# A change to a kernel

A Trainium2 kernel in raw Bass. Each change is traced through the code before it is run; then its result is given, and at the end why.

## The inputs

From the reference program:

~~~python
kernel_name = 'mk_xattn_ffn_d1_seqx_r8_e52e14'
~~~

The reference program's inputs, by name, type and shape:

~~~text
x: float32 [32, 56, 128]
ctx_1024: float32 [32, 1500, 128]
L0_xattn_Wq: float32 [128, 128]
L0_xattn_Wk: float32 [128, 128]
L0_xattn_Wv: float32 [128, 128]
L0_xattn_gru_wih: float32 [384, 128]
L0_xattn_gru_whh: float32 [384, 128]
L0_xattn_gru_bih: float32 [384]
L0_xattn_gru_bhh: float32 [384]
L0_xattn_slot_norm_w: float32 [128]
L0_xattn_input_norm_w: float32 [128]
L0_ffn_router_w: float32 [8, 128]
L0_ffn_w1: float32 [8, 512, 128]
L0_ffn_w2: float32 [8, 128, 512]
~~~

## The kernel

This version passes the check below. Parts that the changes do not touch are left out, as marked.

~~~python
from contextlib import ExitStack
import numpy as np
import concourse.bass as bass
from concourse import mybir
from concourse.alu_op_type import AluOpType as ALU
ACT = mybir.ActivationFunctionType
F32, F16 = mybir.dt.float32, mybir.dt.float16
AX_X = mybir.AxisListType.X
BATCH, SLOTS, D = 32, 56, 128
TOKENS = 1500
TP = 125
TPE = TP + 1
CHUNKS = TOKENS // TP
HALF = CHUNKS // 2
HI, LO = 0, 1
ITERS = 3
PAIR = 8
NPAIR = BATCH // PAIR
GROUP = 2
NG = PAIR // GROUP
GW = GROUP * SLOTS
PW = PAIR * SLOTS
ROWS = 2 * SLOTS
RT = PW // ROWS
STEPS = ITERS * PAIR
GSTEPS = ITERS * NG
RAW = 5
RAW_TILES = 3
STAGES = 4
BANK = 512
TILE_TURNS = 2 * BANK // D
CTILES = 2 * CHUNKS // TILE_TURNS
EXPERTS, HIDDEN = 8, 512
HC = HIDDEN // D
CH = EXPERTS * HC
DOWN_LAG = CTILES
HRING = 4
PADW = PW + D - ROWS
WTILES = EXPERTS
SCALE = float(D) ** -0.5
CTX_UP, QK_UP, ATTN_UP, W_UP = 64.0, 64.0, 2.0 ** 15, 64.0
EPS_RMS, EPS_ATTN, EPS_LN = 1e-6, 1e-6, 1e-5
DMA = 16
XDMA_ROWS = 112
def slot_attention_moe(nc, x, ctx, wq, wk, wv, wih, whh, bih, bhh, slot_w, input_w, router, w1, w2, out):
    with ExitStack() as stack:
        def sb(name, shape, dt=F32):
            return stack.enter_context(nc.sbuf_tensor(name, shape, dt))
        def psum(name, shape):
            return stack.enter_context(nc.psum_tensor(name, shape, F32))
        def sem(name):
            return stack.enter_context(nc.semaphore(name))
# ... lines 53 to 76 left out
        x_in = sb("x_in", [ROWS, RT, D])
        acc = sb("acc", [ROWS, RT, D])
# ... lines 79 to 83 left out
        ycols = sb("ycols", [128, PW])
# ... lines 85 to 89 left out
        router_t = sb("router_t", [128, EXPERTS])
# ... lines 91 to 106 left out
        ident = sb("ident", [128, 128])
# ... lines 108 to 124 left out
        score_ps = psum("score_ps", [128, 4, 512])
        upd_ps = psum("upd_ps", [128, 2, 512])
        gru_ps = psum("gru_ps", [128, 2, 512])
        Q_COLS, QT_COLS, SSQ_COL = slice(0, D), slice(D, D + GW), slice(D + GW, D + GW + 1)
        def router_bank(bank, start, cols):
            return gru_ps[0:ROWS, bank, PW + start:PW + start + cols]
# ... lines 131 to 150 left out
        den_scaled, inv_ready, r_ghn_ready = sem("den_scaled"), sem("inv_ready"), sem("r_ghn_ready")
        soft_ready, attn_hi_ready, attn_ready = sem("soft_ready"), sem("attn_hi_ready"), sem("attn_ready")
        upd_ready, upd_normed = sem("upd_ready"), sem("upd_normed")
        gates_mm, gates_tanh, npre_ready = sem("gates_mm"), sem("gates_tanh"), sem("npre_ready")
# ... lines 155 to 163 left out
        h_turned, x1_ready, var_ready, rstd_ready = sem("h_turned"), sem("x1_ready"), sem("var_ready"), sem("rstd_ready")
        zeros_ready, pads_filled = sem("zeros_ready"), sem("pads_filled")
        y_hi_ready, y_split = sem("y_hi_ready"), sem("y_split")
        wtile_hi = sem("wtile_hi")
        w2_hi_ready, w2_lo_ready = sem("w2_hi_ready"), sem("w2_lo_ready")
        normed_ready, normed_turned, cols_ready = sem("normed_ready"), sem("normed_turned"), sem("cols_ready")
        logits_ready, router_shift, router_exp = sem("logits_ready"), sem("router_shift"), sem("router_exp")
# ... lines 171 to 173 left out
        LN_PER = 3
        LNT_PER = 2 * RT
        assert NG == RT and GW == ROWS
        def ln_tile(t):
            return RT + t + 1
        def tile_done_at(n):
            t, rest = divmod(n - LAG - GROUP - 1, GROUP)
            t -= GSTEPS - NG
            return t if 0 <= t < RT and rest == 0 else None
        def nth(i, per, n):
            return i * per + n
        def wait(eng, semaphore, value):
            eng.wait_ge(semaphore, value)
        def wait_reuse(eng, semaphore, i, per, n):
            if n >= 1:
                eng.wait_ge(semaphore, nth(i, per, n))
        class Chain:
            def __init__(self, eng, semaphore):
                self.eng, self.semaphore, self.base, self.count = eng, semaphore, 0, 0
            def enter(self, base):
                self.base, self.count = base, 0
            def link(self, ins):
                self.count += 1
                ins.then_inc(self.semaphore, 1)
                self.eng.wait_ge(self.semaphore, self.base + self.count)
        PRODUCTS = ((HI, HI), (HI, LO), (LO, HI))
        LAST = GSTEPS - 1
        FIRST_TILES = (RT - 1) * ROWS
        def gate_bank(gs):
            return score_ps[:, 0] if gs == LAST else gru_ps[:, 0]
        LAG = 3
        PREP = PAIR + 2
        FIRST_WTILE = [0, 0, 0, 2, 4, 6, 9, 12, 15, 16, 16]
        def wtiles_at(k):
            return range(FIRST_WTILE[k], FIRST_WTILE[k + 1])
        EARLY = 2
        QUERIES_AT, TURN_Q_AT = 5 * HC + 1, 6 * HC + 3
        def early_at(n):
            b, rest = divmod(n - STEPS, GROUP)
            return b if 0 <= b < EARLY and rest == 0 else None
        ROUNDS = STEPS + LAG + 1
        def gates_at(n):
            gs, rest = divmod(n - LAG - 1, GROUP)
            return gs if 0 <= gs < GSTEPS and rest == 0 else None
        def slots_at(n):
            return gates_at(n - 1)
        def queries_at(n):
            m, rest = divmod(n + 2, GROUP)
            return m if rest == 0 and NG <= m < GSTEPS else None
        def up_home(n):
            return (score_ps if n % 4 < 2 else upd_ps)[:, n % 2, 0:PW]
        def cand_home(gs):
            return upd_ps[:, gs % 2, 2 * GW:3 * GW]
        def z_cand_home(gs):
            return upd_ps[:, gs % 2, 3 * GW:4 * GW]
        def squares(b):
            return ctx_cols[0:TP, b].rearrange("p h c d -> p (h c d)").bitcast(F32)\
                .rearrange("p (c d) -> p c d", c=CHUNKS)
        def cols_tile(b, t):
            flat = ctx_cols[:, b].rearrange("p h c d -> p (h c d)").bitcast(F32)
            return flat[:, t * BANK:(t + 1) * BANK]
        def raw_uses(b):
            return len(range(b % RAW, PAIR, RAW))
        def raw_home(j, b):
            r = b % RAW
            if r < RAW_TILES:
                return ctx_raw[:, r]
            if r == RAW_TILES:
                spare_home = attn[:, :, :, :, :].rearrange("p s h c k -> p (s h c k)").bitcast(F32)
            elif j == 0:
                spare_home = hidden[:, :, :, :].rearrange("p r h w -> p (r h w)").bitcast(F32)
            else:
                spare_home = early
            return spare_home[:, 0:CHUNKS * D].rearrange("p (c d) -> p c d", c=CHUNKS)
        def wait_ctx(eng, j, b):
            wait(eng, ctx_loaded[b % RAW], nth(j, 2 * DMA * raw_uses(b), 2 * DMA * (b // RAW + 1)))
# ... lines 250 to 253 left out
        def batch_of(i, b):
            return i * PAIR + b
        block = stack.enter_context(nc.Block())
        @block.sync
        def _(sp):
# ... lines 259 to 272 left out
            def turn_ctx(j, b):
                wait(sp, rows_ready, nth(j, PAIR, b + 1))
                sp.dma_start(ctx_cols[:, b].rearrange("p h c d -> p (h c) d"),
                             ctx_rows[:, b].rearrange("p h c d -> p (h c d)"), transpose=True)\
                    .then_inc(cols_turned[b], DMA)
            def rows_of(t, j):
                return t[j * PAIR:(j + 1) * PAIR].rearrange("(t b) k d -> (b k) t d", b=2)
# ... lines 280 to 299 left out
            def load_weights(t):
                if t >= STAGES:
                    sp.wait_ge(wtile_turned, t - STAGES + 1)
                if t < WTILES:
                    src = w1[t].rearrange("(c p) d -> p c d", p=128)
                else:
                    src = w2[t - WTILES].rearrange("d (c p) -> d c p", p=128)
                sp.dma_start(stage[:, t % STAGES], src).then_inc(stage_loaded[t % STAGES], DMA)
            for k in range(PAIR):
# ... lines 309 to 311 left out
                load_weights(2 * k + 1)
            def body(i, more):
                if more:
                    for b in range(RAW):
                        load_ctx(i + 1, b)
                    wait(sp, x1_ready, nth(i, RT, RT))
                    sp.dma_start(x_in[:], rows_of(x, i + 1)).then_inc(x_loaded, DMA)
                    for b in range(PAIR):
                        if b + RAW < PAIR:
                            load_ctx(i + 1, b + RAW)
                        turn_ctx(i + 1, b)
                wait(sp, mixed, nth(i, EXPERTS, EXPERTS))
                sp.dma_start(rows_of(out, i), acc[:]).then_inc(out_stored, DMA)
            for i in range(NPAIR):
                body(i, i < NPAIR - 1)
            sp.wait_ge(out_stored, DMA * (NPAIR + 1))
        @block.tensor
        def _(pe):
            def turn_ctx(j, b, t):
# ... lines 331 to 338 left out
                for k in range(TILE_TURNS):
                    part, c = divmod(TILE_TURNS * t + k, CHUNKS)
                    mm = pe.transpose(bank[:, k * D:(k + 1) * D], ctx_rows[:, b, part, c, :], ident16[:, :])
                mm.then_inc(ctx_turned, 1)
            def turn_normed(n):
                wait(pe, normed_ready, n)
                for t in range(RT):
                    mm = pe.transpose(gru_ps[:, 1, t * ROWS:(t + 1) * ROWS], normed[:, t, :],
                                      ident[0:ROWS, 0:ROWS])
                mm.then_inc(normed_turned, RT)
            def turn_slots(i, t):
                wait(pe, h_ready, nth(i, GSTEPS, GSTEPS - NG + t + 1))
                wait_reuse(pe, x1_ready, i, RT, t)
                pe.transpose(gru_ps[0:ROWS, 1, t * D:(t + 1) * D], h[:, t, :], ident[:, :]).then_inc(h_turned, 1)
            def turn_ffn_input(i, t):
                if t == 0:
                    wait(pe, shift_ready, nth(i, STEPS, STEPS))
                wait(pe, normed_ready, nth(i, LNT_PER, ln_tile(t)))
                home = score_ps[:, 2, 0:ROWS] if t == RT - 1 else score_ps[:, 3, t * ROWS:(t + 1) * ROWS]
                pe.transpose(home, normed[:, t, :], ident[0:ROWS, 0:ROWS]).then_inc(normed_turned, 1)
            def queries(i, m):
                g = m % NG
                wait(pe, h_squared, nth(i, GSTEPS, m + 1))
                wait_reuse(pe, qk_ready, i, GSTEPS, m)
                pe.matmul(gru_ps[0:GW, 1, SSQ_COL], h_sq[:, :], ones[:, 0:1], start=True, stop=True)
                pe.matmul(gru_ps[0:GW, 1, Q_COLS], h[:, g, :], wqk[:, :], start=True, stop=True).then_inc(q_mm, 1)
            def first_queries(i):
                wait(pe, h_squared, nth(i, GSTEPS, NG))
                for m in range(NG):
                    pe.matmul(gru_ps[0:GW, 0, m:m + 1], ycols[:, m * GW:(m + 1) * GW], ones[:, 0:1], start=True, stop=True)
                for m in range(NG):
                    mm = pe.matmul(gru_ps[0:GW, 1, m * D:(m + 1) * D], h[:, m, :], wqk[:, :], start=True, stop=True)
                mm.then_inc(q_mm, NG)
            def turn_first_q(i):
                wait(pe, q_ready, nth(i, GSTEPS, NG))
                for m in range(NG):
                    mm = pe.transpose(gru_ps[:, 0, m * GW:(m + 1) * GW], normed[:, m, :], ident[0:GW, 0:GW])
                mm.then_inc(q_turned, NG)
            def turn_q(i, m):
                wait(pe, q_ready, nth(i, GSTEPS, m + 1))
                pe.transpose(gru_ps[:, 1, QT_COLS], q_rows[:, :], ident[0:GW, 0:GW]).then_inc(q_turned, 1)
            def scores(i, s):
                b, g = s % PAIR, (s // GROUP) % NG
# ... lines 382 to 393 left out
                for c in range(CHUNKS):
                    o = (c % HALF) * SLOTS
                    for n, (cp, qp) in enumerate(PRODUCTS):
                        mm = pe.matmul(score_ps[:, 2 * (s % 2) + c // HALF, o:o + SLOTS], ctx_cols[:, b, cp, c, :],
                                       qk[:, g, qp, (b % GROUP) * SLOTS:(b % GROUP + 1) * SLOTS],
                                       start=(n == 0), stop=(n == 2))
                mm.then_inc(scores_ready, 1)
            def update_hi(i, s):
                b, gs = s % PAIR, s // GROUP
# ... lines 403 to 414 left out
            def update_lo(i, s):
                b, gs = s % PAIR, s // GROUP
                wait(pe, attn_ready, nth(i, STEPS, s + 1))
                o = (b % GROUP) * SLOTS
                for c in range(CHUNKS):
                    pe.matmul(upd_ps[:, gs % 2, o:o + SLOTS], ctx_rows[0:TPE, b, HI, c, :],
                              attn[0:TPE, s % 3, LO, c, :], start=False, stop=(c == CHUNKS - 1), skip_group_check=True)
                for c in range(CHUNKS):
                    mm = pe.matmul(upd_ps[:, gs % 2, GW + o:GW + o + SLOTS], ones16[0:TPE, :],
                                   attn[0:TPE, s % 3, LO, c, :], start=False, stop=(c == CHUNKS - 1),
                                   skip_group_check=True)
                mm.then_inc(upd_ready, 1)
            GATE_COLS = [slice(k * GW, (k + 1) * GW) for k in range(4)]
            def gates_of_slots(i, gs):
                if gs == LAST:
                    wait(pe, shift_ready, nth(i, STEPS, STEPS - 1))
                else:
                    wait_reuse(pe, npre_ready, i, GSTEPS, gs)
                for part in range(3):
                    cols = GATE_COLS[part if part < 2 else 3]
                    mm = pe.matmul(gate_bank(gs)[:, cols], wh_t[:, part * D:(part + 1) * D], h[:, gs % NG, :],
                                   start=(part == 0), stop=(part == 2), skip_group_check=True)
                mm.then_inc(last_ghn_mm if gs == LAST else ghn_mm, 1)
            def gates_of_updates(i, gs):
                wait(pe, upd_normed, nth(i, GSTEPS, gs + 1))
                if gs == LAST:
                    wait(pe, last_ghn_ready, nth(i, 1, 1))
                else:
                    wait(pe, ghn_ready, nth(i, LAST, gs + 1))
                for part in range(3):
                    mm = pe.matmul(gate_bank(gs)[:, GATE_COLS[part]], wx_t[:, part * D:(part + 1) * D], upd[:, :],
                                   start=False, stop=True, skip_group_check=True)
                mm.then_inc(gates_mm, 1)
            def up(i, n):
                e, c = divmod(n, HC)
                if i == NPAIR - 1:
                    wait_reuse(pe, hid_ready, 0, CH, n - 3)
                elif n > 3:
                    wait(pe, gelu_ready, nth(i, CH, n - 3))
                for k, (wp, yp) in enumerate(PRODUCTS):
                    mm = pe.matmul(up_home(n), w1_t[:, wp, e, c * D:(c + 1) * D], ycols16[:, yp, :],
                                   start=(k == 0), stop=(k == 2))
                mm.then_inc(up_ready, 1)
            def down(i, n):
                e, c = divmod(n, HC)
                wait(pe, gelu_ready, nth(i, CH, n + 1))
                if c == 0:
                    wait_reuse(pe, mixed, i, EXPERTS, e - 1)
                for t in range(RT):
                    mm = pe.matmul(score_ps[0:ROWS, 2 + e % 2, t * D:(t + 1) * D],
                                   hidden32[:, n % HRING, t * ROWS:(t + 1) * ROWS], w2_t[:, e, c * D:(c + 1) * D],
                                   start=(c == 0 and t == 0), stop=(c == HC - 1), skip_group_check=True)
                mm.then_inc(down_ready, 1)
            def last_down(i, n):
                e, c = divmod(n, HC)
# ... lines 470 to 474 left out
                for t in range(RT):
                    for k, (hp, wp) in enumerate(PRODUCTS):
                        mm = pe.matmul(score_ps[:, 2 + e % 2, t * D:(t + 1) * D],
                                       hidden[:, n % HRING, hp, t * ROWS:t * ROWS + D],
                                       w2_split[:, wp, e, c * D:(c + 1) * D], start=(c == 0 and t == 0 and k == 0),
                                       stop=(c == HC - 1 and k == 2), skip_group_check=True)
                mm.then_inc(down_ready, 1)
            pe.wait_ge(consts_ready, 1)
            pe.wait_ge(vec_loaded, 4 * DMA)
            pe.transpose(gru_ps[:, 0, 0:8], vec_raw[:, :], ident[0:8, 0:8]).then_inc(setup_mm, 1)
            pe.wait_ge(wq_loaded, DMA)
            pe.wait_ge(wk_loaded, DMA)
            pe.matmul(score_ps[:, 0, 0:D], wq_sb[:, :], wk_sb[:, :], start=True, stop=True).then_inc(setup_mm, 1)
            pe.wait_ge(gruw_loaded, 2 * DMA)
            for side in range(2):
                for g in range(3):
                    mm = pe.transpose(score_ps[:, 1 + side, g * D:(g + 1) * D], gru_raw[:, 3 * side + g, :], ident[:, :])
                mm.then_inc(setup_mm, 1)
            pe.wait_ge(router_loaded, DMA)
            pe.transpose(score_ps[:, 3, 0:EXPERTS], router_raw[:, :], ident[0:EXPERTS, 0:EXPERTS]).then_inc(setup_mm, 1)
            pe.wait_ge(wv_loaded, DMA)
            pe.wait_ge(setup_copied, 5)
            pe.matmul(score_ps[:, 0, 0:3 * D], wv_sb[:, :], wih_t[:, :], start=True, stop=True).then_inc(setup_mm, 1)
            pe.wait_ge(setup_copied, 6)
            pe.wait_ge(pads_filled, DMA)
            turn_normed(RT)
            for k in range(2, PREP):
                turn_ctx(0, k - 2, 0)
                turn_ctx(0, k - 2, 1)
                for t in wtiles_at(k):
# ... lines 505 to 507 left out
                    for c in range(HC):
                        mm = pe.transpose(score_ps[:, t % 4, c * D:(c + 1) * D], stage[:, t % STAGES, c, :], ident[:, :])
                    mm.then_inc(wtile_turned, 1)
                turn_ctx(0, k - 2, 2)
                if k == 3:
# ... lines 513 to 517 left out
            def body(i, more):
# ... lines 519 to 535 left out
                update_lo(i, STEPS - 4)
                gates_of_slots(i, LAST)
                gates_of_slots(i, LAST - 1)
                update_hi(i, STEPS - 3)
                update_lo(i, STEPS - 3)
                update_hi(i, STEPS - 2)
                update_hi(i, STEPS - 1)
                update_lo(i, STEPS - 2)
                turn_slots(i, 1)
                update_lo(i, STEPS - 1)
                gates_of_updates(i, LAST - 1)
                gates_of_updates(i, LAST)
                turn_ffn_input(i, 0)
                turn_slots(i, 2)
                turn_slots(i, 3)
                turn_ffn_input(i, 1)
                turn_ffn_input(i, 2)
                for t in range(RT):
                    if t == 0:
                        wait(pe, cols_ready, nth(i, LN_PER, 2))
                    if t == RT - 1:
                        turn_ffn_input(i, RT - 1)
                        wait(pe, cols_ready, nth(i, LN_PER, 3))
                    mm = pe.matmul(gru_ps[0:ROWS, 0, t * EXPERTS:(t + 1) * EXPERTS],
                                   ycols[:, t * ROWS:(t + 1) * ROWS], router_t[:, :], start=True, stop=True)
                mm.then_inc(logits_ready, 1)
                if i == 0:
                    pe.wait_ge(wtile_copied, 2 * WTILES)
                wait(pe, y_split, nth(i, 2, 2))
                for n in range(CH + DOWN_LAG):
                    if n < CH:
                        up(i, n)
                    if n >= DOWN_LAG and more:
                        down(i, n - DOWN_LAG)
                    elif n >= DOWN_LAG:
                        last_down(i, n - DOWN_LAG)
                    if more and n == 4 * HC + 2:
                        turn_normed(nth(i + 1, LNT_PER, RT))
                    if more and n == QUERIES_AT:
                        first_queries(i + 1)
                    if more and n == TURN_Q_AT:
                        turn_first_q(i + 1)
                if more:
                    scores(i + 1, 0)
                    wait(pe, mixed, nth(i, EXPERTS, EXPERTS))
            for i in range(NPAIR):
                body(i, i < NPAIR - 1)
        EXP_TANH = "exp_and_others"
        @block.scalar
        def _(act):
            def square_ctx(j, b):
                wait_ctx(act, j, b)
                nc.scalar.activation(squares(b), raw_home(j, b)[0:TP], ACT.Square, scale=1.0 / CTX_UP)\
                    .then_inc(squared, 1)
            def rows_hi(j, b):
                wait(act, ctx_scaled, nth(j, PAIR, b + 1))
                nc.scalar.copy(ctx_rows[0:TP, b, HI], raw_home(j, b)[0:TP]).then_inc(rows_hi_ready, 1)
            def copy_turned(j, b, t):
                wait(act, ctx_turned, nth(j, CTILES * PAIR, CTILES * b + t + 1))
                nc.scalar.copy(cols_tile(b, t), upd_ps[:, (CTILES * b + t) % 2, :]).then_inc(cols_by_act, 1)
            def copy_cols(dst, bank, n):
                wait(act, normed_turned, n)
                nc.scalar.copy(dst, bank[:, 0:PW]).then_inc(cols_ready, 1)
            def square_h(i, m):
                wait(act, h_ready, nth(i, GSTEPS, m - NG + 1))
                wait_reuse(act, q_mm, i, GSTEPS, m)
                nc.scalar.activation(h_sq[:, :], h[:, m % NG, :], ACT.Square).then_inc(h_squared, 1)
            def sum_of_squares(i, m):
                wait(act, q_mm, nth(i, GSTEPS, m + 1))
                nc.scalar.activation(h_ms[:, :], gru_ps[0:GW, 1, SSQ_COL], ACT.Identity, bias=h_eps[:, :], scale=1.0)\
                    .then_inc(h_ms_ready, 1)
            def scale_q(i, m):
                wait(act, h_rstd_ready, nth(i, GSTEPS, m + 1))
                nc.scalar.activation(q_rows[:, :], gru_ps[0:GW, 1, Q_COLS], ACT.Copy, scale=h_rstd[:, :])\
                    .then_inc(q_ready, 1)
            def qk_hi(i, m):
                wait(act, q_turned, nth(i, GSTEPS, m + 1))
                nc.scalar.activation(qk[:, m % NG, HI, :], gru_ps[:, 1, QT_COLS], ACT.Copy, scale=key_scale[:, :])\
                    .then_inc(qk_hi_ready, 1)
            def first_square_h(i):
                nc.scalar.activation(ycols[:, :], hflat, ACT.Square).then_inc(h_squared, NG)
            def first_sum_of_squares(i):
                wait(act, q_mm, nth(i, GSTEPS, NG))
                nc.scalar.activation(first_ms[:, :], gru_ps[0:GW, 0, 0:NG], ACT.Identity, bias=h_eps[:, :], scale=1.0)\
                    .then_inc(h_ms_ready, NG)
            def scale_first_q(i):
                wait(act, h_rstd_ready, nth(i, GSTEPS, NG))
                for m in range(NG):
                    ins = nc.scalar.activation(normed[:, m, :], gru_ps[0:GW, 1, m * D:(m + 1) * D], ACT.Copy,
                                               scale=first_rstd[:, m:m + 1])
                ins.then_inc(q_ready, NG)
            def first_qk_hi(i):
                wait(act, q_turned, nth(i, GSTEPS, NG))
                nc.scalar.activation(qk[:, :, HI, :], gru_ps[:, 0, 0:PW].rearrange("p (g w) -> p g w", g=NG), ACT.Copy,
                                     scale=key_scale[:, :]).then_inc(qk_hi_ready, NG)
# ... lines 631 to 660 left out
            def gate_tanh(i, gs):
                wait(act, gates_mm, nth(i, GSTEPS, gs + 1))
                wait_reuse(act, z_ready, i, GSTEPS, gs)
                for part in range(2):
                    nc.scalar.activation(gates[:, part * GW:(part + 1) * GW],
                                         gate_bank(gs)[:, part * GW:(part + 1) * GW], ACT.Tanh,
                                         bias=half_rz[:, part:part + 1], scale=0.5).then_inc(gates_tanh, 1)
            def gate_of_state(i, gs):
                wait(act, gates_tanh, nth(i, 2 * GSTEPS, 2 * gs + 2))
                wait_reuse(act, h_ready, i, GSTEPS, gs - 1)
                nc.scalar.activation(z_gate[:, gs % 2, :], gates[:, GW:2 * GW], ACT.Identity, bias=half_col[:, :],
                                     scale=0.5).then_inc(z_ready, 1)
            def candidate(i, gs):
                wait(act, npre_ready, nth(i, GSTEPS, gs + 1))
                nc.scalar.activation(cand_home(gs), npre[:, :], ACT.Tanh, bias=vec[:, 2:3]).then_inc(cand_ready, 1)
            def attn_hi(i, s):
                wait(act, soft_ready, nth(i, STEPS, s + 1))
                wait_reuse(act, upd_ready, i, STEPS, s - 2)
                nc.scalar.copy(attn[0:TP, s % 3, HI], soft[0:TP, s % 4]).then_inc(attn_hi_ready, 1)
            def halve_ghn(i, gs):
                if gs == LAST:
                    wait(act, last_ghn_mm, nth(i, 1, 1))
                else:
                    wait(act, ghn_mm, nth(i, LAST, gs + 1))
                nc.scalar.activation(gate_bank(gs)[:, 3 * GW:4 * GW], gate_bank(gs)[:, 3 * GW:4 * GW], ACT.Identity,
                                     bias=half_bhn[:, :], scale=0.5)\
                    .then_inc(last_ghn_ready if gs == LAST else ghn_ready, 1)
            def exponentials(i, n):
                wait(act, shift_ready, nth(i, STEPS, n + 1))
                nc.scalar.activation(soft[0:TP, n % 4], soft[0:TP, n % 4], ACT.Exp, scale=1.0 / QK_UP)\
                    .then_inc(exp_ready, 1)
            def body(i, more):
# ... lines 693 to 706 left out
                    if done is not None:
                        candidate(i, done)
                    exponentials(i, n)
                    if m is not None:
                        qk_hi(i, m)
                gate_tanh(i, LAST - 2)
                gate_of_state(i, LAST - 2)
                attn_hi(i, STEPS - 3)
                exponentials(i, STEPS - 1)
                halve_ghn(i, LAST)
                candidate(i, LAST - 2)
                halve_ghn(i, LAST - 1)
                if more:
                    square_ctx(i + 1, 0)
                attn_hi(i, STEPS - 2)
                attn_hi(i, STEPS - 1)
                if more:
                    square_ctx(i + 1, 1)
                gate_tanh(i, LAST - 1)
                gate_of_state(i, LAST - 1)
                candidate(i, LAST - 1)
                gate_tanh(i, LAST)
                gate_of_state(i, LAST)
                candidate(i, LAST)
                for n, (cols, bank) in enumerate(((slice(0, FIRST_TILES), score_ps[:, 3, 0:FIRST_TILES]),
                                                  (slice(FIRST_TILES, PW), score_ps[:, 2, 0:ROWS]))):
                    wait(act, normed_turned, nth(i, LNT_PER, ln_tile(RT - 2 + n)))
                    nc.scalar.copy(ycols[:, cols], bank).then_inc(cols_ready, 1)
                    nc.scalar.copy(ycols16[:, HI, cols], bank).then_inc(y_hi_ready, 1)
                wait(act, router_shift, nth(i, 1, 1))
                nc.scalar.activation(rs_e[:], rs_z[:], ACT.Exp).then_inc(router_exp, 1)
                act.preload_act_table(ACT.Gelu)
                def split_down_weights(e):
                    if e == 0:
                        wait(act, rows_ready, nth(NPAIR - 1, PAIR, PAIR))
                    nc.scalar.copy(w2_split[:, HI, e, :], w2_t[:, e, :]).then_inc(w2_hi_ready, 1)
                def hid_hi(n):
                    wait(act, gelu_ready, nth(i, CH, n + 1))
                    if n == 0:
                        wait(act, zeros_ready, 2)
                    wait_reuse(act, down_ready, i, CH, n - HRING + 1)
                    nc.scalar.copy(hidden[:, n % HRING, HI, 0:PW], up_home(n)).then_inc(hid_hi_ready, 1)
                for n in range(CH):
                    wait(act, up_ready, nth(i, CH, n + 1))
# ... lines 751 to 760 left out
                    if more:
# ... lines 762 to 769 left out
                        if n == QUERIES_AT - 1:
                            wait(act, cols_ready, nth(i + 1, LN_PER, 1))
                            first_square_h(i + 1)
                        if n == QUERIES_AT + 1:
# ... lines 774 to 785 left out
        def _(pool):
            chain = Chain(pool, pool_order)
            CTX_LINKS, LN_LINKS = 2, 1
            PRO = 4 + CTX_LINKS * PAIR + LN_LINKS
            PER = CTX_LINKS * PAIR + LN_LINKS + LN_LINKS * RT
            def root_ctx(j, b):
                r = b % 2
                wait(pool, ssq_ready, nth(j, PAIR, b + 1))
                chain.link(nc.gpsimd.tensor_tensor(ctx_ms[0:TP, r], ssq[0:TP, r], ssq_eps[0:TP, :], ALU.add))
                chain.link(nc.gpsimd.tensor_tensor(ctx_rstd[0:TP, r], ctx_ms[0:TP, r], mhalf[0:TP, :], ALU.pow))
            def multiply_ctx(j, b):
                rows = raw_home(j, b)[0:TP]
                nc.gpsimd.tensor_tensor(rows, rows, ctx_rstd[0:TP, b % 2].unsqueeze(2).to_broadcast([TP, CHUNKS, D]),
                                        ALU.mult).then_inc(ctx_scaled, 1)
            def scale_ctx(j, b):
                root_ctx(j, b)
                multiply_ctx(j, b)
            def rstd_rows(n):
                wait(pool, var_ready, n)
                chain.link(nc.gpsimd.tensor_tensor(row_var[:, :], mv[:, :, 1], var_eps[:, :], ALU.add))
                nc.gpsimd.tensor_tensor(row_rstd[:, :], row_var[:, :], mhalf[0:ROWS, 0:RT], ALU.pow)\
                    .then_inc(rstd_ready, RT)
            def rstd_tile(i, t):
                wait(pool, var_ready, nth(i, LNT_PER, ln_tile(t)))
                chain.link(nc.gpsimd.tensor_tensor(row_var[:, t:t + 1], mv[:, t, 1:2], var_eps[:, 0:1], ALU.add))
                nc.gpsimd.tensor_tensor(row_rstd[:, t:t + 1], row_var[:, t:t + 1], mhalf[0:ROWS, 0:1], ALU.pow)\
                    .then_inc(rstd_ready, 1)
            def rstd_h(i, m):
                wait(pool, h_ms_ready, nth(i, GSTEPS, m + 1))
                nc.gpsimd.tensor_tensor(h_rstd[:, :], h_ms[:, :], mhalf[0:GW, 0:1], ALU.pow).then_inc(h_rstd_ready, 1)
            def first_rstd_h(i):
                wait(pool, h_ms_ready, nth(i, GSTEPS, NG))
                nc.gpsimd.tensor_tensor(first_rstd[:, :], first_ms[:, :], mhalf[0:GW, 0:NG], ALU.pow)\
                    .then_inc(h_rstd_ready, NG)
# ... lines 820 to 839 left out
            def keep_slots(i, gs):
                wait(pool, z_ready, nth(i, GSTEPS, gs + 1))
                nc.gpsimd.tensor_tensor(zh[:, gs % 2, :], z_gate[:, gs % 2, :], h[:, gs % NG, :], ALU.mult)\
                    .then_inc(zh_ready, 1)
            def attn_lo(i, s):
                wait(pool, attn_hi_ready, nth(i, STEPS, s + 1))
                nc.gpsimd.tensor_tensor(attn[0:TP, s % 3, LO], soft[0:TP, s % 4], attn[0:TP, s % 3, HI],
                                        ALU.subtract).then_inc(attn_ready, 1)
# ... lines 848 to 892 left out
        def _(dve):
            chain = Chain(dve, dve_order)
            LN_LINKS, ROUTER_LINKS = 1, 17
            PRO = 2 + LN_LINKS
            PER = LN_LINKS + LN_LINKS * RT + ROUTER_LINKS
            def sum_squares(j, b):
                wait(dve, squared, nth(j, PAIR, b + 1))
                wait_reuse(dve, ctx_scaled, j, PAIR, b - 1)
                nc.vector.tensor_reduce(ssq[0:TP, b % 2], squares(b), AX_X, ALU.add).then_inc(ssq_ready, 1)
            def rows_lo(j, b):
                wait(dve, rows_hi_ready, nth(j, PAIR, b + 1))
                nc.vector.tensor_tensor(ctx_rows[0:TP, b, LO], raw_home(j, b)[0:TP], ctx_rows[0:TP, b, HI],
                                        ALU.subtract).then_inc(rows_ready, 1)
            def copy_turned(j, b):
                wait(dve, ctx_turned, nth(j, CTILES * PAIR, CTILES * b + 1))
                nc.vector.tensor_copy(cols_tile(b, 0), upd_ps[:, (CTILES * b) % 2, :]).then_inc(cols_by_dve, 1)
            def row_stats(src):
                for t in range(RT):
                    ins = nc.vector.bn_stats(stats[:, t, :], src[:, t, :])
                chain.link(ins)
                nc.vector.memset(spare[:, :], 0.0)
                for t in range(RT):
                    ins = nc.vector.bn_aggr(mv[:, t, :], stats[:, t, :])
                ins.then_inc(var_ready, RT)
            def normalize(src, n):
                wait(dve, rstd_ready, n)
                for t in range(RT):
                    ins = nc.vector.tensor_scalar(normed[:, t, :], src[:, t, :], mv[:, t, 0:1], row_rstd[:, t:t + 1],
                                                  ALU.subtract, ALU.mult)
                ins.then_inc(normed_ready, RT)
            def add_slots(i, t):
                wait(dve, h_turned, nth(i, RT, t + 1))
                if t == 0:
                    wait(dve, out_stored, nth(i, DMA, DMA))
                nc.vector.tensor_tensor(acc[:, t, :], gru_ps[0:ROWS, 1, t * D:(t + 1) * D], x_in[:, t, :], ALU.add)\
                    .then_inc(x1_ready, 1)
                wait(dve, x1_ready, nth(i, RT, t + 1))
                chain.link(nc.vector.bn_stats(stats[:, t, :], acc[:, t, :]))
                nc.vector.memset(spare[:, :], 0.0)
                nc.vector.bn_aggr(mv[:, t, :], stats[:, t, :]).then_inc(var_ready, 1)
            def norm_tile(i, t):
                wait(dve, rstd_ready, nth(i, LNT_PER, ln_tile(t)))
                nc.vector.tensor_scalar(normed[:, t, :], acc[:, t, :], mv[:, t, 0:1], row_rstd[:, t:t + 1],
                                        ALU.subtract, ALU.mult).then_inc(normed_ready, 1)
            def qk_lo(i, m):
                wait(dve, qk_hi_ready, nth(i, GSTEPS, m + 1))
                nc.vector.scalar_tensor_tensor(out=qk[:, m % NG, LO, :], in0=gru_ps[:, 1, QT_COLS],
                                               scalar=key_scale[:, :], in1=qk[:, m % NG, HI, :],
                                               op0=ALU.mult, op1=ALU.subtract).then_inc(qk_ready, 1)
            def first_qk_lo(i):
                wait(dve, qk_hi_ready, nth(i, GSTEPS, NG))
                nc.vector.scalar_tensor_tensor(out=qk[:, :, LO, :],
                                               in0=gru_ps[:, 0, 0:PW].rearrange("p (g w) -> p g w", g=NG),
                                               scalar=key_scale[:, :], in1=qk[:, :, HI, :],
                                               op0=ALU.mult, op1=ALU.subtract).then_inc(qk_ready, NG)
# ... lines 948 to 961 left out
            dve.wait_ge(setup_mm, 2)
            nc.vector.tensor_scalar(wqk[:, :], score_ps[:, 0, 0:D], vec[:, 6:7], None, ALU.mult).then_inc(setup_copied, 1)
            dve.wait_ge(x_loaded, DMA)
            row_stats(x_in)
            sum_squares(0, 1)
            dve.wait_ge(setup_mm, 3)
            nc.vector.tensor_copy(wih_t[:, :], score_ps[:, 1, 0:3 * D]).then_inc(setup_copied, 1)
            dve.wait_ge(setup_mm, 4)
            nc.vector.tensor_copy(wh_t[:, :], score_ps[:, 2, 0:3 * D]).then_inc(setup_copied, 1)
            dve.wait_ge(setup_mm, 5)
            nc.vector.tensor_copy(router_t[:, :], score_ps[:, 3, 0:EXPERTS]).then_inc(setup_copied, 1)
            dve.wait_ge(setup_mm, 6)
            nc.vector.tensor_scalar(wx_t[:, :], score_ps[:, 0, 0:3 * D], value_scale[:, :], None, ALU.mult)\
# ... lines 975 to 996 left out
            def wide(a):
                return a.unsqueeze(2).to_broadcast([ROWS, RT, EXPERTS])
            def router_probs(i):
                logits = gru_ps[0:ROWS, 0, 0:RT * EXPERTS].rearrange("p (t e) -> p t e", e=EXPERTS)
                wait(dve, logits_ready, nth(i, 1, 1))
                chain.link(nc.vector.tensor_reduce(rs_m[:], logits, AX_X, ALU.max))
                nc.vector.tensor_tensor(rs_z[:], logits, wide(rs_m[:]), ALU.subtract).then_inc(router_shift, 1)
                wait(dve, router_exp, nth(i, 1, 1))
                chain.link(nc.vector.tensor_reduce(ps_m, rs_e[:], AX_X, ALU.add))
                chain.link(nc.vector.reciprocal(ps_m, ps_m))
                chain.link(nc.vector.tensor_tensor(rs_p[:], rs_e[:], wide(ps_m), ALU.mult))
            def largest(src, dst):
                chain.link(nc.vector.tensor_reduce(ps_m, src[:], AX_X, ALU.max))
                chain.link(nc.vector.tensor_tensor(ps_k, src[:], wide(ps_m), ALU.is_equal))
                chain.link(nc.vector.tensor_tensor(ps_k, ps_k, rank[:], ALU.mult))
                chain.link(nc.vector.tensor_reduce(rs_m[:], ps_k, AX_X, ALU.max))
                chain.link(nc.vector.tensor_tensor(dst, ps_k, wide(rs_m[:]), ALU.is_equal))
            def second_largest():
                chain.link(nc.vector.scalar_tensor_tensor(out=rs_q[:], in0=ps_1, scalar=-2.0, in1=rs_p[:],
                                                          op0=ALU.mult, op1=ALU.add))
                largest(rs_q, rs_z[:])
            def mix_weights():
                chain.link(nc.vector.tensor_tensor(ps_picks, ps_1, rs_z[:], ALU.add))
                chain.link(nc.vector.scalar_tensor_tensor(out=mix[:], in0=ps_picks, scalar=1.0 / W_UP, in1=rs_p[:],
                                                          op0=ALU.mult, op1=ALU.mult))
            def banks(n):
                return score_ps[0:TP, 2 * (n % 2):2 * (n % 2) + 2, 0:HALF * SLOTS].rearrange("p h (c k) -> p h c k", k=SLOTS)
            def den_home(s, k):
                o = HALF * SLOTS + k * CHUNKS
                return score_ps[0:TP, 2 * ((s + 1) % 2) + 1, o:o + CHUNKS]
            def maxima(i, n):
                wait(dve, scores_ready, nth(i, STEPS, n + 1))
                nc.vector.tensor_reduce(top[0:TP, n % 2], banks(n), AX_X, ALU.max).then_inc(max_ready, 1)
            def subtract_maxima(i, n):
                wait(dve, max_ready, nth(i, STEPS, n + 1))
                wait_reuse(dve, attn_ready, i, STEPS, n - 3)
                tops = top[0:TP, n % 2].rearrange("p (h c) -> p h c", h=2).unsqueeze(3).to_broadcast([TP, 2, HALF, SLOTS])
                nc.vector.tensor_tensor(soft[0:TP, n % 4].rearrange("p (h c) k -> p h c k", h=2), banks(n), tops,
                                        ALU.subtract).then_inc(shift_ready, 1)
            def slot_sums(i, s):
                wait(dve, exp_ready, nth(i, STEPS, s + 1))
                nc.vector.tensor_reduce(den_home(s, 0), soft[0:TP, s % 4], AX_X, ALU.add).then_inc(den_ready, 1)
            def lower_sums(i, s):
                wait(dve, den_ready, nth(i, STEPS, s + 1))
                nc.vector.tensor_scalar(den_home(s, 1), den_home(s, 0), 1.0 / ATTN_UP, None, ALU.mult)\
                    .then_inc(den_scaled, 1)
            def invert_sums(i, s):
                wait(dve, den_scaled, nth(i, STEPS, s + 1))
                wait_reuse(dve, soft_ready, i, STEPS, s - 1)
                nc.vector.reciprocal(rden[0:TP, s % 2], den_home(s, 1)).then_inc(rden_ready, 1)
            def divide_by_sums(i, s):
                wait(dve, rden_ready, nth(i, STEPS, s + 1))
                a = soft[0:TP, s % 4]
                nc.vector.tensor_tensor(a, a, rden[0:TP, s % 2].unsqueeze(2).to_broadcast([TP, CHUNKS, SLOTS]),
                                        ALU.mult).then_inc(soft_ready, 1)
            def before_candidate(i, gs):
                if gs == LAST:
                    wait(dve, last_ghn_ready, nth(i, 1, 1))
                    wait(dve, cand_ready, nth(i, GSTEPS, gs))
                else:
                    wait(dve, ghn_ready, nth(i, LAST, gs + 1))
                wait(dve, gates_tanh, nth(i, 2 * GSTEPS, 2 * gs + 2))
                nc.vector.scalar_tensor_tensor(out=npre[:, :], in0=gates[:, 0:GW], scalar=1.0,
                                               in1=gate_bank(gs)[:, 3 * GW:4 * GW],
                                               op0=ALU.add, op1=ALU.mult).then_inc(r_ghn_ready, 1)
                wait(dve, r_ghn_ready, nth(i, GSTEPS, gs + 1))
                nc.vector.tensor_tensor(npre[:, :], gate_bank(gs)[:, 2 * GW:3 * GW], npre[:, :], ALU.add)\
                    .then_inc(npre_ready, 1)
            def scale_candidate(i, gs):
                wait(dve, cand_ready, nth(i, GSTEPS, gs + 1))
                nc.vector.scalar_tensor_tensor(out=z_cand_home(gs), in0=z_gate[:, gs % 2, :], scalar=1.0,
                                               in1=cand_home(gs), op0=ALU.subtract, op1=ALU.mult)\
                    .then_inc(cand_scaled, 1)
            def new_slots(i, gs):
                wait(dve, cand_scaled, nth(i, GSTEPS, gs + 1))
                wait(dve, zh_ready, nth(i, GSTEPS, gs + 1))
                nc.vector.tensor_tensor(h[:, gs % NG, :], zh[:, gs % 2, :], z_cand_home(gs), ALU.subtract)\
                    .then_inc(h_ready, 1)
            def divide_update(i, gs):
                wait(dve, upd_ready, nth(i, STEPS, GROUP * (gs + 1)))
                nc.vector.reciprocal(inv_sum[:, :], upd_ps[:, gs % 2, GW:2 * GW]).then_inc(inv_ready, 1)
                wait(dve, inv_ready, nth(i, GSTEPS, gs + 1))
                if gs == LAST:
                    wait(dve, gates_mm, nth(i, GSTEPS, gs))
                nc.vector.tensor_tensor(upd[:, :], upd_ps[:, gs % 2, 0:GW], inv_sum[:, :], ALU.mult)\
                    .then_inc(upd_normed, 1)
            def body(i, more):
# ... lines 1084 to 1114 left out
                scale_candidate(i, LAST - 2)
                new_slots(i, LAST - 2)
                divide_update(i, LAST - 1)
                add_slots(i, 0)
                if more:
                    sum_squares(i + 1, 0)
                divide_update(i, LAST)
                before_candidate(i, LAST - 1)
                add_slots(i, 1)
                before_candidate(i, LAST)
                scale_candidate(i, LAST - 1)
                new_slots(i, LAST - 1)
                norm_tile(i, 0)
                scale_candidate(i, LAST)
                new_slots(i, LAST)
                add_slots(i, 2)
                add_slots(i, 3)
                for t in range(1, RT):
                    norm_tile(i, t)
                for n, (cols, bank) in enumerate(((slice(0, FIRST_TILES), score_ps[:, 3, 0:FIRST_TILES]),
                                                  (slice(FIRST_TILES, PW), score_ps[:, 2, 0:ROWS]))):
                    wait(dve, y_hi_ready, nth(i, 2, n + 1))
                    wait(dve, cols_ready, nth(i, LN_PER, n + 2))
                    nc.vector.tensor_tensor(ycols16[:, LO, cols], bank, ycols16[:, HI, cols], ALU.subtract)\
                        .then_inc(y_split, 1)
                router_probs(i)
                if more:
                    sum_squares(i + 1, 1)
                for n in range(CH + HC):
                    e, c = divmod(n, HC)
                    if 1 <= n <= CH and not more:
                        k = n - 1
                        wait(dve, hid_hi_ready, k + 1)
                        nc.vector.tensor_tensor(hidden[:, k % HRING, LO, 0:PW], up_home(k),
                                                hidden[:, k % HRING, HI, 0:PW], ALU.subtract).then_inc(hid_ready, 1)
# ... lines 1150 to 1180 left out
_INS = ['x', 'ctx_1024', 'L0_xattn_Wq', 'L0_xattn_Wk', 'L0_xattn_Wv', 'L0_xattn_gru_wih', 'L0_xattn_gru_whh',
        'L0_xattn_gru_bih', 'L0_xattn_gru_bhh', 'L0_xattn_slot_norm_w', 'L0_xattn_input_norm_w',
        'L0_ffn_router_w', 'L0_ffn_w1', 'L0_ffn_w2']
_OUT = ((32, 56, 128), 'float32')
def kernel(**inputs):
# ... lines 1186 to 1191 left out
    for name in _INS:
        a = _np.ascontiguousarray(inputs[name])
        arrays[f"in_{name}_dram"] = a
        args.append(nc.dram_tensor(f"in_{name}_dram", a.shape, _mybir.dt.from_np(a.dtype), kind="ExternalInput").ap())
    dt = _mybir.dt.from_np(_np.dtype(_OUT[1]))
    args.append(nc.dram_tensor("out_0_dram", _OUT[0], dt, kind="ExternalOutput").ap())
# ... lines 1198 to 1201 left out
~~~

## The check

Each version is built for the chip and then run in the instruction-level simulator with its race detector on. The run must end, and the outputs must be finite and agree with the reference within bounds. A version can fail by a data race, a semaphore race, a deadlock, NaN or inf, wrong values, a read of memory that it has not written, or a refusal by the build. The simulator fills memory that was never written with NaN and refuses most reads of bytes that still belong to an earlier tile.

## Change 1, to the kernel above

~~~diff
--- before.py
+++ after.py
@@ -224,6 +224,8 @@
             return (score_ps if n % 4 < 2 else upd_ps)[:, n % 2, 0:PW]
         def cand_home(gs):
             return upd_ps[:, gs % 2, 2 * GW:3 * GW]
+        def slots_home(t):
+            return score_ps[0:ROWS, 1, 0:D] if t == RT - 1 else gru_ps[0:ROWS, 1, t * D:(t + 1) * D]
         def z_cand_home(gs):
             return upd_ps[:, gs % 2, 3 * GW:4 * GW]
         def squares(b):
@@ -348,8 +350,9 @@
                 mm.then_inc(normed_turned, RT)
             def turn_slots(i, t):
                 wait(pe, h_ready, nth(i, GSTEPS, GSTEPS - NG + t + 1))
-                wait_reuse(pe, x1_ready, i, RT, t)
-                pe.transpose(gru_ps[0:ROWS, 1, t * D:(t + 1) * D], h[:, t, :], ident[:, :]).then_inc(h_turned, 1)
+                if t < RT - 1:
+                    wait_reuse(pe, x1_ready, i, RT, t)
+                pe.transpose(slots_home(t), h[:, t, :], ident[:, :]).then_inc(h_turned, 1)
             def turn_ffn_input(i, t):
                 if t == 0:
                     wait(pe, shift_ready, nth(i, STEPS, STEPS))
@@ -445,6 +448,9 @@
                     mm = pe.matmul(gate_bank(gs)[:, GATE_COLS[part]], wx_t[:, part * D:(part + 1) * D], upd[:, :],
                                    start=False, stop=True, skip_group_check=True)
                 mm.then_inc(gates_mm, 1)
+            def router_logits(t):
+                return pe.matmul(gru_ps[0:ROWS, 0, t * EXPERTS:(t + 1) * EXPERTS],
+                                 ycols[:, t * ROWS:(t + 1) * ROWS], router_t[:, :], start=True, stop=True)
             def up(i, n):
                 e, c = divmod(n, HC)
                 if i == NPAIR - 1:
@@ -545,26 +551,22 @@
                 update_lo(i, STEPS - 1)
                 gates_of_updates(i, LAST - 1)
                 gates_of_updates(i, LAST)
-                turn_ffn_input(i, 0)
                 turn_slots(i, 2)
                 turn_slots(i, 3)
-                turn_ffn_input(i, 1)
-                turn_ffn_input(i, 2)
                 for t in range(RT):
-                    if t == 0:
-                        wait(pe, cols_ready, nth(i, LN_PER, 2))
-                    if t == RT - 1:
-                        turn_ffn_input(i, RT - 1)
-                        wait(pe, cols_ready, nth(i, LN_PER, 3))
-                    mm = pe.matmul(gru_ps[0:ROWS, 0, t * EXPERTS:(t + 1) * EXPERTS],
-                                   ycols[:, t * ROWS:(t + 1) * ROWS], router_t[:, :], start=True, stop=True)
-                mm.then_inc(logits_ready, 1)
+                    turn_ffn_input(i, t)
+                wait(pe, cols_ready, nth(i, LN_PER, 2))
+                for t in range(RT - 1):
+                    router_logits(t)
                 if i == 0:
                     pe.wait_ge(wtile_copied, 2 * WTILES)
                 wait(pe, y_split, nth(i, 2, 2))
                 for n in range(CH + DOWN_LAG):
                     if n < CH:
                         up(i, n)
+                    if n == 0:
+                        wait(pe, cols_ready, nth(i, LN_PER, 3))
+                        router_logits(RT - 1).then_inc(logits_ready, 1)
                     if n >= DOWN_LAG and more:
                         down(i, n - DOWN_LAG)
                     elif n >= DOWN_LAG:
@@ -716,11 +718,10 @@
                 halve_ghn(i, LAST)
                 candidate(i, LAST - 2)
                 halve_ghn(i, LAST - 1)
-                if more:
-                    square_ctx(i + 1, 0)
                 attn_hi(i, STEPS - 2)
                 attn_hi(i, STEPS - 1)
                 if more:
+                    square_ctx(i + 1, 0)
                     square_ctx(i + 1, 1)
                 gate_tanh(i, LAST - 1)
                 gate_of_state(i, LAST - 1)
@@ -731,8 +732,12 @@
                 for n, (cols, bank) in enumerate(((slice(0, FIRST_TILES), score_ps[:, 3, 0:FIRST_TILES]),
                                                   (slice(FIRST_TILES, PW), score_ps[:, 2, 0:ROWS]))):
                     wait(act, normed_turned, nth(i, LNT_PER, ln_tile(RT - 2 + n)))
-                    nc.scalar.copy(ycols[:, cols], bank).then_inc(cols_ready, 1)
+                    if n == 0:
+                        nc.scalar.copy(ycols[:, cols], bank).then_inc(cols_ready, 1)
                     nc.scalar.copy(ycols16[:, HI, cols], bank).then_inc(y_hi_ready, 1)
+                    if n == 1:
+                        wait(act, y_split, nth(i, 2, 2))
+                        nc.scalar.copy(ycols[:, cols], bank).then_inc(cols_ready, 1)
                 wait(act, router_shift, nth(i, 1, 1))
                 nc.scalar.activation(rs_e[:], rs_z[:], ACT.Exp).then_inc(router_exp, 1)
                 act.preload_act_table(ACT.Gelu)
@@ -924,7 +929,7 @@
                 wait(dve, h_turned, nth(i, RT, t + 1))
                 if t == 0:
                     wait(dve, out_stored, nth(i, DMA, DMA))
-                nc.vector.tensor_tensor(acc[:, t, :], gru_ps[0:ROWS, 1, t * D:(t + 1) * D], x_in[:, t, :], ALU.add)\
+                nc.vector.tensor_tensor(acc[:, t, :], slots_home(t), x_in[:, t, :], ALU.add)\
                     .then_inc(x1_ready, 1)
                 wait(dve, x1_ready, nth(i, RT, t + 1))
                 chain.link(nc.vector.bn_stats(stats[:, t, :], acc[:, t, :]))
@@ -1055,7 +1060,7 @@
                     wait(dve, cand_ready, nth(i, GSTEPS, gs))
                 else:
                     wait(dve, ghn_ready, nth(i, LAST, gs + 1))
-                wait(dve, gates_tanh, nth(i, 2 * GSTEPS, 2 * gs + 2))
+                wait(dve, gates_tanh, nth(i, 2 * GSTEPS, 2 * gs + 1))
                 nc.vector.scalar_tensor_tensor(out=npre[:, :], in0=gates[:, 0:GW], scalar=1.0,
                                                in1=gate_bank(gs)[:, 3 * GW:4 * GW],
                                                op0=ALU.add, op1=ALU.mult).then_inc(r_ghn_ready, 1)
@@ -1124,17 +1129,18 @@
                 before_candidate(i, LAST)
                 scale_candidate(i, LAST - 1)
                 new_slots(i, LAST - 1)
-                norm_tile(i, 0)
                 scale_candidate(i, LAST)
                 new_slots(i, LAST)
                 add_slots(i, 2)
+                norm_tile(i, 0)
                 add_slots(i, 3)
                 for t in range(1, RT):
                     norm_tile(i, t)
                 for n, (cols, bank) in enumerate(((slice(0, FIRST_TILES), score_ps[:, 3, 0:FIRST_TILES]),
                                                   (slice(FIRST_TILES, PW), score_ps[:, 2, 0:ROWS]))):
                     wait(dve, y_hi_ready, nth(i, 2, n + 1))
-                    wait(dve, cols_ready, nth(i, LN_PER, n + 2))
+                    if n == 0:
+                        wait(dve, cols_ready, nth(i, LN_PER, 2))
                     nc.vector.tensor_tensor(ycols16[:, LO, cols], bank, ycols16[:, HI, cols], ALU.subtract)\
                         .then_inc(y_split, 1)
                 router_probs(i)
~~~

### Trace

**Step 1, the hunks.**
- `slots_home(t)`: new name. For t=3 it is `score_ps[0:112, 1, 0:128]`, otherwise `gru_ps` bank 1.
- `turn_slots`: the t=3 wait on `x1_ready` goes, and the output goes to `slots_home(t)`.
- `router_logits(t)`: new helper, writes `gru_ps` bank 0 columns 8t..8t+8, reads `ycols`, `router_t`.
- PE body: slot turns 2 and 3 precede `turn_ffn_input` 0..3. Logits 0..2 come before the `y_split` wait, and logit 3 comes after `up(i, 0)` with `cols_ready` 3.
- ACT: `square_ctx(i + 1, 0)` moves behind `attn_hi(i, STEPS - 1)`.
- ACT: the second `ycols` copy moves behind `y_hi_ready` 2 and a new wait `y_split` 2.
- DVE `add_slots`: reads `slots_home(t)`.
- DVE `before_candidate`: the `gates_tanh` threshold goes from 2gs+2 to 2gs+1, for `gates` and `gate_bank(gs)`.
- DVE: `norm_tile(i, 0)` moves behind `add_slots(i, 2)`. The `cols_ready` 3 wait goes.

**Step 2, `slots_home(3)` in score bank 1.** Constants: RT=4, ROWS=112, STEPS=24, GSTEPS=12, LAST=11. Who used the bank last? Scores of s=22 use banks 0 and 1. `den_home(23, k)` is bank 1 from column 336. `turn_slots(i, 3)` waits `h_ready` 12, which comes from `new_slots(LAST)` on DVE. That stands behind `divide_update(LAST)`, which waits `upd_ready` 24, which needs attention 23 and thus the finished divisor. The older reads are over. The shape [112, 128] is the same fp32 width in one bank. The next writer is `up(i, 1)`. PE waits `y_split` 2 before it, and DVE itself has waited `x1_ready` 4 by then. This buffer is safe.

**Step 3, the dropped `x1_ready` wait.** For t=2 the wait for 2 remains, so `gru_ps` bank 1 is free of `add_slots(1)`. For t=3 PE writes another bank than the one `add_slots(2)` reads, so the removed wait guarded nothing that is left.

**Step 4, can the new PE/DVE order block?** DVE runs `new_slots(11)`, `add_slots(2)` (h_turned 3), `norm_tile(0)` (rstd_ready 5), `add_slots(3)` (h_turned 4), then tiles 1..3. PE runs turn 2 (h_ready 11, x1_ready 2), turn 3 (h_ready 12), then FFN turns (normed_ready 5..8). Each wait points to an earlier position of the other engine. `mv`, `row_rstd` and `normed` have a column or slice per t, and `norm_tile` adds no chain link. It closes without a cycle. The Pool body is left out, but its `rstd_tile(0)` needs only `var_ready` 5, which has not moved.

**Step 5, FFN banks 3 and 2.** Tiles 0..2 fill bank 3, and tile 3 fills bank 2. ACT at n=0 waits `normed_turned` 7 and copies twice from bank 3. DVE waits `y_hi_ready` 1 and `cols_ready` 2, so it reads afterwards. At n=1 ACT waits for 8 and writes `ycols16` HI (`y_hi_ready` 2). DVE reads bank 2 and gives `y_split` 2. Only then does ACT copy bank 2 to `ycols` (`cols_ready` 3). The two engines take turns. DVE needs no `cols_ready` 3 here, so no deadlock.

**Step 6, logits after `up(0)`.** `up(0)` writes score bank 0 and has no reuse wait. PE then waits `cols_ready` 3 and writes logits 24..31 in `gru_ps` bank 0. Each logit is a single start/stop matmul, so cleared bits lose nothing. `down(i, 0)` comes at n=3 in score bank 2, behind `cols_ready` 3. ACT needs `router_shift`, which needs `logits_ready`. PE gives it without needing gelu, as `gelu_ready` first counts at n=4. `first_square_h` overwrites `ycols` only after `router_shift` has been waited for, so after `logits_ready`. Nothing breaks.

**Step 7, `square_ctx(i + 1, 0)`.** DVE waits `squared` in `sum_squares(i + 1, 0)` before `divide_update(LAST)`. ACT must now first pass `attn_hi(22)` and `attn_hi(23)`: `soft_ready` 24 and `upd_ready` 20 and 21. The latter is `update_lo(20)`, which PE runs first of the printed tail. `divide_by_sums(23)` does not appear in the printed DVE tail, so it lies before it, in omitted lines. No cycle appears.

**Step 8, `gates_tanh` lowered by one.** ACT issues two tanh instructions:
`gate_bank(gs)[:, part * GW:(part + 1) * GW], ACT.Tanh`, each with `then_inc(gates_tanh, 1)`. For gs=10 part 0 brings the count to 21 and part 1 to 22. DVE formerly waited for 22, now 21. `gates[:, 0:GW]` is part 0's output, so the SBUF value is ready.

What about PSUM? DVE's first instruction has `in1=gate_bank(gs)[:, 3 * GW:4 * GW]`, columns 336..448 of `gru_ps` bank 0. ACT part 1 reads columns 112..224 of the same bank, over the same 128 partitions. Does another wait order them? DVE's `ghn_ready` 11 comes from `halve_ghn(LAST - 1)`, which stands before `gate_tanh(LAST - 1)` on ACT. `upd_ready` and `h_turned` come from PE work that does not need part 1. Nothing closes it.

For gs=11 the bank is `score_ps[:, 0]`. The waits are `last_ghn_ready`, `cand_ready` 11 and `gates_tanh` 23. `candidate(10)` precedes `gate_tanh(11)`, so again part 1 is free to run beside DVE's read, and even beside the second read of columns 224..336.

The Trainium skill's PSUM page says that ScalarE and VectorE on one bank × quadrant at once collide, reads against reads and disjoint columns included, with wrong data for the readers. Part 1 starts right behind part 0, exactly when DVE is released, so the overlap is likely as well as permitted.

**Step 9, the write that followed.** Except for `LAST`, `gates_of_slots(gs + 1)` waits `npre_ready`, then writes the gate bank with `start=(part == 0)`. Formerly `npre_ready` implied that part 1 had finished reading. Now it implies only part 0. For gs=9 to 10, PE's write of columns 112..224 may meet ACT's read, unless an omitted DVE wait (for example on `exp_ready` 24) happens to come earlier. Those body lines are left out, so this one is only possible. The collision of step 8 rests wholly on printed lines.

**Step 10, weighing.** Steps 2 to 7 close by printed waits. The lowered threshold removes the only order between ACT's second tanh and DVE's read of the same bank, in every pair, for gs=10 and 11. No count is short, so no hang is expected. The values may still be right in a simulator, but the unordered bank access should be reported first. The remaining doubt is whether two reads of one bank are counted. Step 9 adds a possible write-against-read pair. The forecast is a data race.

Verdict before the run: it fails with a data race (chance of passing: 14 in 100).

### Result

The version failed with a data race.

~~~text
PsumBankConflict: PSUM bank conflict (core 0): DVE READ(gru_ps) and the earlier Activation READ(gru_ps) both use PSUM bank 6, partitions 0-31, and nothing orders them: the earlier instruction is Activation instruction #59 and engine DVE is only synchronized with Activation instructions through #58.
Prior Instruction I-12553 : ACT Activation out=[dt.float32@gates_set+112:[[224, 128], [1, 112]]] in=[dt.float32@gru_ps_set+112:[[1024, 128], [1, 112]], dt.float32@half_rz_set+1:[[2, 128], [1, 1]], 0.5, 0] func=ActivationFunctionType.Tanh  update:S[gates_tanh]++1
Current Instruction I-15471 : DVE TensorScalarPtr wait:S[gates_tanh]>=1 out=[dt.float32@npre_set:[[112, 128], [1, 112]]] in=[dt.float32@gates_set:[[224, 128], [1, 112]], 1, dt.float32@gru_ps_set+336:[[1024, 128], [1, 112]]] op0=AluOpType.add reverse0=False op1=AluOpType.mult reverse1=False apply_transpose=False is_tensor_scalar_addr=False is_scalar_tensor_tensor=True is_tensor_tensor_scan=False negate_second_output=False  update:S[r_ghn_ready]++1
~~~

## Trying a fix

Step 8 found it: the lowered `gates_tanh` threshold. The message shows gs=0: `wait:S[gates_tanh]>=1` admits DVE's read at offset 336 of `gru_ps`, bank 6, while Activation #59, part 1's tanh at offset 112, stays unordered. A repair can count both tanhs again, for every gs.

~~~diff
--- before.py
+++ after.py
@@ -1061,5 +1061,5 @@
                 else:
                     wait(dve, ghn_ready, nth(i, LAST, gs + 1))
-                wait(dve, gates_tanh, nth(i, 2 * GSTEPS, 2 * gs + 1))
+                wait(dve, gates_tanh, nth(i, 2 * GSTEPS, 2 * gs + 2))
                 nc.vector.scalar_tensor_tensor(out=npre[:, :], in0=gates[:, 0:GW], scalar=1.0,
                                                in1=gate_bank(gs)[:, 3 * GW:4 * GW],
~~~

Waiting for 2gs+2 puts both tanh reads before DVE's two reads of the gate bank, and through `npre_ready` before PE's next write there. Both tanhs precede `candidate(gs)` on ACT without needing it, so no cycle arises. `slots_home(3)`, the late fourth logit and the second `ycols` copy behind `y_split` close by printed waits. The remaining risk is a fault in omitted lines around `square_ctx(i + 1, 0)`. Chance of passing: 90 in 100.

The patched version passed the check.

The pass confirms that counting both tanhs again satisfies the check, though the patched version was not run on a chip. This cures the fault with one line. It gives up only the change's overlap of DVE's gate-bank reads with part 1's tanh. No printed place needs the same mending. The other moves stayed in and passed together; none was tested alone.

## Why change 1 failed

The deciding rule is on the Trainium skill's PSUM page: two engines on one bank and quadrant at once collide, a ScalarE read with a VectorE read and disjoint columns included. The page measured error 1004 and wrong data for the readers, so a chip would be harmed whenever the two overlap.

Before the change, the count of `2 * gs + 2` protected these lines. It covered the bank as well as the operand `gates[:, 0:GW]`, which part 0 alone completes.

The trace in hindsight. The forecast was right. Step 8 decided it: it named the lowered threshold, part 1's read at 112..224 and DVE's read at 336..448.

Step 10 is too narrow: "in every pair, for gs=10 and 11". The reported pair is gs=0.

Step 6 has a false detail: "`gelu_ready` first counts at n=4". With DOWN_LAG 3, `down(i, 0)` already waits `gelu_ready` 1 at n=3. The logit at n=0 still comes before it.

The result settles step 10's doubt: read against read is counted. Step 9's write against part 1 was not reported; the patched version's full count excludes it. Step 7 rested partly on left-out lines for `divide_by_sums(23)`.

To carry over. When a wait is lowered because its operand is already complete, check which instructions the higher count also covered, and whether any of them touches the same PSUM bank and quadrant, even as a read of other columns.
